# A change to a kernel

A Trainium2 kernel in raw Bass. Each change is traced through the code before it is run; then its result is given, and at the end why.

## The inputs

From the reference program:

~~~python
kernel_name = 'mk_gnn_resnorm_d4_gnn_r16_5ad15f'
~~~

The reference program's inputs, by name, type and shape:

~~~text
x: float32 [3125, 128]
src: int32 [103125]
dst: int32 [103125]
edge_weight: float32 [103125]
L0_gnn_Wq: float32 [128, 128]
L0_gnn_bq: float32 [128]
L0_gnn_Wk: float32 [128, 128]
L0_gnn_bk: float32 [128]
L0_gnn_Wv: float32 [128, 128]
L0_gnn_bv: float32 [128]
L0_gnn_Wo: float32 [128, 128]
L0_gnn_bo: float32 [128]
L0_gnn_ln1_g: float32 [128]
L0_gnn_ln1_b: float32 [128]
L0_gnn_W1: float32 [128, 512]
L0_gnn_b1: float32 [512]
L0_gnn_W2: float32 [512, 128]
L0_gnn_b2: float32 [128]
L0_gnn_ln2_g: float32 [128]
L0_gnn_ln2_b: float32 [128]
L1_gnn_W_self: float32 [2, 128, 128]
L1_gnn_b_self: float32 [2, 128]
L1_gnn_W_neigh: float32 [2, 128, 128]
L1_gnn_b_neigh: float32 [2, 128]
L1_gnn_layer_bias: float32 [2, 128]
L1_gnn_W_agg: float32 [128, 128]
L1_gnn_b_agg: float32 [128]
L2_gnn_W1l: float32 [128, 128]
L2_gnn_b1l: float32 [128]
L2_gnn_W1r: float32 [128, 128]
L2_gnn_b1r: float32 [128]
L2_gnn_a1: float32 [4, 32]
L2_gnn_c1: float32 [128]
L2_gnn_g1: float32 [128]
L2_gnn_be1: float32 [128]
L2_gnn_W2l: float32 [128, 128]
L2_gnn_b2l: float32 [128]
L2_gnn_W2r: float32 [128, 128]
L2_gnn_b2r: float32 [128]
L2_gnn_a2: float32 [4, 32]
L2_gnn_c2: float32 [128]
L2_gnn_g2: float32 [128]
L2_gnn_be2: float32 [128]
L2_gnn_W3l: float32 [128, 128]
L2_gnn_b3l: float32 [128]
L2_gnn_W3r: float32 [128, 128]
L2_gnn_b3r: float32 [128]
L2_gnn_a3: float32 [1, 128]
L2_gnn_c3: float32 [128]
L2_gnn_g3: float32 [128]
L2_gnn_be3: float32 [128]
L3_gnn_W: float32 [128, 128]
L3_gnn_b: float32 [128]
L3_gnn_gamma: float32 [128]
L3_gnn_beta: float32 [128]
~~~

## The kernel

This version passes the check below. Parts that the changes do not touch are left out, as marked.

~~~python
from contextlib import ExitStack
import concourse.bass as bass
import concourse.mybir as mybir
F32 = mybir.dt.float32
I32 = mybir.dt.int32
ALU = mybir.AluOpType
ACT = mybir.ActivationFunctionType
BF16 = mybir.dt.bfloat16
X_AXIS = mybir.AxisListType.X
P = 128
N_NODES = 3125
N_EDGES = 103125
D = 128
BLOCKS = -(-N_NODES // P)
# ... lines 15 to 23 left out
BODY = 16
TURNS = -(-(CHUNKS + BLOCKS - 1) // BODY)
STEPS = TURNS * BODY
# ... lines 27 to 35 left out
EDGES_PER_ROW = CHUNKS + 2
# ... lines 37 to 71 left out
PORTION = 32
PORTIONS = STEPS // PORTION
# ... lines 74 to 83 left out
RING_PORTIONS = 3
# ... lines 85 to 89 left out
        self.sem, self.base = sem, 0
    def at(self, n):
        return n + self.base
    def advance(self, n):
        self.base += n
class Builder:
    def __init__(self, nc, ctx, ins, out):
        self.nc, self.ctx, self.ins, self.out = nc, ctx, ins, out
        self.counts = {}
        self.names = 0
    def sb(self, ctx, name, shape, dt=F32, side="left"):
        self.names += 1
        return ctx.enter_context(self.nc.sbuf_tensor(f"{name}_{self.names}", shape, dt, side=side))
# ... lines 103 to 107 left out
    def count(self, name):
        if name not in self.counts:
            self.counts[name] = Count(self.ctx.enter_context(self.nc.semaphore(f"s_{name}")))
        return self.counts[name]
# ... lines 112 to 115 left out
        self.eng, self.count, self.n = eng, count, 0
# ... lines 117 to 134 left out
        self.ordered = {e: order_of(e) for e in ("tensor", "vector", "scalar", "sync")}
# ... lines 136 to 173 left out
        for i, (step, g) in enumerate(self.ordered["vector"]):
# ... lines 175 to 182 left out
        (name, e, after, emit), g = self.ordered["tensor"][at]
# ... lines 184 to 188 left out
        for at in self.of_group[self.groups[-1]]:
# ... lines 190 to 200 left out
def grp(t, g, width=WIDE):
# ... lines 202 to 236 left out
def add_step(name, dst, a, b, after, op=ALU.add):
# ... lines 238 to 248 left out
def layernorm_steps(B, name, dst, src, after, gamma=None, beta=None):
# ... lines 250 to 260 left out
        return eng.activation(grp(rs, g, GROUP), var, ACT.Sqrt, bias=B.eps[:, 0:1])
# ... lines 262 to 316 left out
        self.B, self.tab, self.dst_f, self.step_f, self.ones = B, tab, dst_f, step_f, ones
# ... lines 318 to 325 left out
        self.before, self.after = B.sb(ctx, "before", [P, P]), B.sb(ctx, "after", [P, P])
# ... lines 327 to 352 left out
def sort_edges_if_needed(B, order):
    nc = B.nc
    tab, keys, counters, placed = order.tab, order.keys, order.counters, order.placed
    flag, before, after, edge_p, zero = order.flag, order.before, order.after, order.edge_p, order.zero
    token, wait_holder = B.count("sort_token").sem, B.count("sort_wait_holder").sem
    moved_in = [B.count(f"sort_moved{j}").sem for j in range(5)]
    with ExitStack() as ctx:
# ... lines 360 to 362 left out
        key, count, rank, total, later, place = (
            B.sb(ctx, n, [P, 1]) for n in ("key", "count", "rank", "total", "later", "place"))
# ... lines 365 to 416 left out
        def program(which):
            def run(eng):
                unsorted = eng.value_load(flag[0:1, 0:1], min_val=0, max_val=1)
                with eng.If(unsorted):
                    if which == "vector":
                        eng.sem_inc(token, 1)
                    at = 1
                    for moved, (steps, turns) in zip(moved_in, phases):
                        per = sum(n for _, n, _ in steps)
                        moves_per = sum(16 for e, _, _ in steps if e == "gpsimd")
                        def turn(c):
                            done, m = at, 0
                            for e, n, emit in steps:
                                if e == which:
                                    eng.wait_ge(token, c * per + done)
                                if e == which == "gpsimd":
                                    eng.sem_inc(wait_holder, 1)
# ... lines 434 to 436 left out
                                    eng.sem_inc(token, 1)
# ... lines 438 to 462 left out
        before = "xt"
# ... lines 464 to 472 left out
def lay_out_edges(B, queries):
# ... lines 474 to 479 left out
    B.keys = B.dram("keys", [L + 2, 1])
    keys = B.keys.tensor
    flat = {"src": ins["src"], "dst": ins["dst"], "w": ins["edge_weight"]}
    with ExitStack() as ctx:
# ... lines 484 to 538 left out
        with nc.Block() as block:
            @block.sync
            def _(eng):
# ... lines 542 to 550 left out
                for q, (k, t) in enumerate(full.items()):
                    whole = bass.AP(tensor=tab[k].tensor, offset=0, ap=[[EDGES_PER_ROW, P], [1, EDGES_PER_ROW]])
                    eng.dma_start(whole, t[:, :]).then_inc(kept[q].sem, 16)
# ... lines 554 to 637 left out
        B.tab = tab
# ... lines 639 to 693 left out
class BlockRegisters:
    def __init__(self, B, eng, groups):
        self.B, self.eng = B, eng
        self.regs = [eng.alloc_register(f"block{B.fresh()}") for q in range(groups)]
    def load(self, first, groups, n):
        regs = self.regs[first:first + groups]
        self.eng.load(regs, self.B.blocks[0:1, bass.ds(n * GROUP, groups * GROUP)].bitcast(I32))
        return [self.eng.snap(r, donate=True, min_val=0, max_val=(1 << 30) - 1) for r in regs]
    def held(self, at):
        return self.eng.snap(self.regs[at], min_val=0, max_val=(1 << 30) - 1)
# ... lines 704 to 708 left out
def gather_rows(B, eng, slots, table, width, s, sems):
    eng.indirect_dma_start(slots[:, s * width:(s + 1) * width], None, table,
                           bass.IndirectOffsetOnAxis(ap=B.index_ring[:, s:s + 1], axis=0)
                           ).then_inc(sems[s].sem, 16)
def clear_sums(B, eng):
    for b in range(8):
        eng.matmul(B.bank(b), B.zeros[:, 0:P], B.zeros[:, :], start=True, stop=True, skip_group_check=True)
class AdjacencySteps:
    def __init__(self, B, ctx):
        self.lo, self.at, self.w = (B.sb(ctx, n, [P, A_PAD]) for n in ("adj_lo", "adj_at", "adj_w"))
# ... lines 719 to 723 left out
def lay_out_adjacency(B, A, free):
# ... lines 725 to 730 left out
    with ExitStack() as ctx:
        first_i = B.sb(ctx, "first_i", [P, 1], I32)
# ... lines 733 to 735 left out
        target_i = B.sb(ctx, "target_i", [P, TARGETS], I32)
        window_i = B.sb(ctx, "window_i", [P, TARGETS], I32)
        step_i = B.sb(ctx, "a_step_i", [P, A_COLS], I32)
        iota_i = B.sb(ctx, "a_iota_i", [P, SPAN], I32)
        target, window_no, row_f, start_f = (B.sb(ctx, n, [P, TARGETS]) for n in ("target", "window_no", "row_f", "start_f"))
        row_i, start_i = (B.sb(ctx, n, [P, TARGETS], I32) for n in ("a_row_i", "a_start_i"))
        hay = B.sb(ctx, "hay", [P, TARGETS, EDGES_PER_ROW], I32)
# ... lines 743 to 745 left out
        chunk_i = B.sb(ctx, "a_chunk_i", [P, A_COLS], I32)
        rows = {k: B.sb(ctx, "a_rows_" + k, [P, A_COLS, P], F32 if k == "w" else I32) for k in B.tab}
        hi_i, lo_i = (B.sb(ctx, n, [P, A_COLS, P], I32) for n in ("hi_i", "lo_i"))
        at, lo, dst = (B.sb(ctx, n, [P, A_COLS, P]) for n in ("a_at", "a_lo", "a_dst"))
        w_row, last, fin, tmp, read = (free[0:1, j * A_PAD:(j + 1) * A_PAD] for j in range(5))
        spare_i = B.sb(ctx, "spare_i", [1, A_STEPS // 2], I32)
        spare = B.sb(ctx, "spare", [1, A_STEPS // 2])
        w_int, fin_int, part_int = (B.sb(ctx, n, [1, A_PAD], I32) for n in ("w_int", "fin_int", "part_int"))
        with nc.Block() as block:
# ... lines 755 to 772 left out
            def _(eng):
# ... lines 774 to 797 left out
                link(eng.tensor_scalar(start_i[:, :], start_i[:, :], 7, None, ALU.arith_shift_right))
# ... lines 799 to 825 left out
        with nc.Block() as block:
# ... lines 827 to 836 left out
            def _(eng):
# ... lines 838 to 847 left out
                link(eng.tensor_scalar(bank_int[:, :], part_int[:, :], 1, None, ALU.arith_shift_right))
# ... lines 849 to 851 left out
                def slot(out, of, ahead, n=A_PAD):
                    link(eng.tensor_scalar(tmp[:, 0:n], of[:, 0:n], float(ahead), None, ALU.add))
                    link(eng.tensor_scalar(part_int[:, 0:n], tmp[:, 0:n], float(DIVIDE_BY_SLOTS), None, ALU.mult))
                    link(eng.tensor_scalar(part_int[:, 0:n], part_int[:, 0:n], 16, None, ALU.arith_shift_right))
# ... lines 856 to 877 left out
                link(eng.tensor_scalar(part_int[:, :], w_int[:, :], BLOCK_WINDOWS.bit_length() - 1, None, ALU.arith_shift_right))
# ... lines 879 to 885 left out
                link(eng.tensor_scalar(part_int[:, 0:BLOCKS - 1], part_int[:, 0:BLOCKS - 1], 1, None, ALU.arith_shift_right))
# ... lines 887 to 890 left out
                link(eng.tensor_scalar(hi_i[:, :, :], rows["src"][:, :, :], 7, None, ALU.arith_shift_right))
# ... lines 892 to 895 left out
                link(eng.tensor_tensor(dst[:, :, :], rows["dst"][:, :, :], window[:, :].rearrange(
                    "p (c o) -> p c o", o=1).to_broadcast([P, A_COLS, P]), ALU.subtract))
# ... lines 898 to 929 left out
def dot_scores_and_adjacency(B, A, table, heads, queries, logits, loads):
    nc = B.nc
    width = 2 * D
    dim = D // heads
    with ExitStack() as ctx:
        rows = B.sb(ctx, "rows", [P, RING_STEPS * width])
# ... lines 936 to 940 left out
        at = B.sb(ctx, "at_hot", [P, A_HOTS, A_GROUP, SPAN])
# ... lines 942 to 946 left out
        hots, weighed, summed, copied, room, stored = (
            B.count("adj_" + n) for n in ("hots", "weighed", "summed", "copied", "room", "stored"))
        wait_holder = B.count("wait_holder")
        def group_rows(q, lo_col):
            return rows[:, q * GROUP * width:(q + 1) * GROUP * width].rearrange(
                "p (k w) -> p k w", w=width)[:, :, lo_col:lo_col + D]
        def steps_of(t, n, k):
            return t[:, bass.ds(n * A_GROUP + k, 2)].rearrange("p (k o) -> p k o", o=1)
        with nc.Block() as block:
            @block.gpsimd
            def _(eng):
                with eng.Fori(0, RING_TURNS) as i:
                    for h in range(RING_GROUPS // 2):
                        eng.wait_ge(index.sem, index.at(h + 1) + i * (RING_GROUPS // 2))
                        for q in range(2 * h, 2 * h + 2):
                            eng.wait_ge(kept[q].sem, kept[q].at(0) + i * 16)
                            eng.sem_inc(wait_holder.sem, 1)
                            for s in range(q * GROUP, (q + 1) * GROUP):
                                gather_rows(B, eng, rows, table, width, s, landed)
            @block.sync
            def _(eng):
                eng.sem_inc(room.sem, 2)
# ... lines 969 to 971 left out
                with eng.Fori(0, BLOCKS) as b:
                    eng.load(end, A.end_table[0:1, bass.ds(b, 1)])
                    eng.wait_ge(copied.sem, eng.snap(end, min_val=1, max_val=A_STEPS // 2) + copied.at(A_SLOTS))
                    eng.dma_start(B.adj[bass.ds(b * P, P), :].rearrange("p (h d) -> p h d", d=P),
                                  lines[:, :, bass.ds((b % 2) * P, P)]).then_inc(stored.sem, 16)
                    eng.wait_ge(stored.sem, stored.at(16) + b * 16)
                    eng.sem_inc(room.sem, 1)
# ... lines 979 to 983 left out
            def _(eng):
# ... lines 985 to 1007 left out
                with eng.Fori(0, RING_TURNS) as i:
                    for q in range(RING_GROUPS):
                        n = i * RING_GROUPS + q
                        if q % 2 == 0:
# ... lines 1012 to 1014 left out
                            eng.load(regs[q // 2], A.evac_table[0:1, bass.ds(pair * (A_TURN // 2), A_TURN // 2)].bitcast(I32))
                            twos = [eng.snap(r, donate=True, min_val=0, max_val=(1 << 31) - 1) for r in regs[q // 2]]
                            eng.reg_alu(need, twos[0] // NEED_FIELD, 31, ALU.bitwise_and)
                            eng.wait_ge(room.sem, eng.snap(need, min_val=0, max_val=BLOCKS - 1) + (room.at(0) + 1))
# ... lines 1019 to 1024 left out
                        for k in range(A_PAIRS):
# ... lines 1026 to 1029 left out
                            read = field(twos[j // 2], 16 * (j % 2) + READ_FIELD.bit_length() - 1, 8, A_SLOTS - 1, 512) + A_BANK * 512
# ... lines 1031 to 1040 left out
            def _(eng):
                eng.sem_inc(zed.sem, RING_GROUPS * 2)
                def make_adjacency_hots(n, slot):
                    eng.wait_ge(summed.sem, summed.at(A_PAIRS) + n * A_PAIRS)
                    for k in range(0, A_GROUP, 2):
                        ins = eng.tensor_tensor(at[:, slot, k:k + 2, :],
                                                A.iota[:, :].rearrange("p (o n) -> p o n", o=1).to_broadcast([P, 2, SPAN]),
                                                steps_of(A.at, n, k).to_broadcast([P, 2, SPAN]), ALU.is_equal)
# ... lines 1049 to 1069 left out
            def _(eng):
                eng.sem_inc(asked.sem, 2)
                eng.sem_inc(summed.sem, A_HOTS * A_PAIRS)
                eng.sem_inc(copied.sem, A_SLOTS)
# ... lines 1074 to 1077 left out
                with eng.Fori(0, RING_TURNS) as i:
                    for q in range(RING_GROUPS):
                        n = i * RING_GROUPS + q
                        if q % 2 == 0:
                            pair = i * (RING_GROUPS // 2) + q // 2
                            eng.load(regs[q // 2], A.pe_table[0:1, bass.ds(pair * A_TURN, A_TURN)].bitcast(I32))
                            slots = [eng.snap(r, donate=True, min_val=0, max_val=(1 << 31) - 1) for r in regs[q // 2]]
# ... lines 1085 to 1094 left out
                        for k in range(A_GROUP):
                            j = (q % 2) * A_GROUP + k
                            if k % 2 == 0:
                                eng.wait_ge(copied.sem, copied.at(2 + k // 2) + n * A_PAIRS)
                                after = field(slots[j // 4], 8 * (j % 4) + 4, 8, A_SLOTS - 1, 512) + A_BANK * 512
                                eng.matmul(B.ps[:, bass.ds(after + SPAN, 8)], B.zeros[:, 0:P], B.zeros[:, 0:8],
# ... lines 1101 to 1125 left out
        stored.advance(16 * BLOCKS)
# ... lines 1127 to 1143 left out
class AdjacencyPieces:
    def __init__(self, B, ctx, side="left", groups=range(GROUPS)):
        self.B, self.groups = B, list(groups)
# ... lines 1147 to 1150 left out
    def width(self, g):
        return min(GROUP, BLOCKS - g * GROUP)
    def fetch(self, eng, n):
        g, c = self.order[n]
        adj = self.B.adj.rearrange("(b p) (h d) -> p b h d", p=P, d=P)
        eng.dma_start(self.tile[:, n % RING, 0:self.width(g), :, :],
                      adj[:, g * GROUP:g * GROUP + self.width(g), c * HI_PIECE:(c + 1) * HI_PIECE, :]
# ... lines 1158 to 1161 left out
def adjacency_pass(B, x, pieces, beside=None, then=None):
    nc = B.nc
    loaded, used = pieces.loaded, pieces.used
    with nc.Block() as block:
# ... lines 1166 to 1173 left out
        def _(eng):
            eng.matmul(B.bank(GROUPS - 1), B.zeros[:, 0:P], B.zeros[:, :], start=True, stop=True, skip_group_check=True)
            for n, (g, c) in enumerate(pieces.order):
                eng.wait_ge(loaded[n % RING].sem, loaded[n % RING].at(16 * (n // RING + 1)))
                for h in range(HI_PIECE):
                    b = c * HI_PIECE + h
                    ins = eng.matmul(B.ps[:, g * WIDE:g * WIDE + pieces.width(g) * P], x[:, b * D:(b + 1) * D],
                                     pieces.tile[:, n % RING, 0:pieces.width(g), h, :],
# ... lines 1182 to 1194 left out
            block.vector(then.program("vector"))
    for r in range(RING):
        loaded[r].advance(16 * len(range(r, len(pieces.order), RING)))
    used.advance(len(pieces.order))
    if then:
# ... lines 1200 to 1206 stand in the diff
        self.rows_of_layers = [(wt["a"], wt["lin"]) for wt in gat.weights.values()]
        self.B, self.turned, self.biases, self.loads = B, turned, biases, loads
        assert len(turned) == 5 and len(biases) == 4
        self.ve, self.pe, self.dma, self.stored, self.turn, self.copied, self.summed = (
            B.count("portion_" + n) for n in ("ve", "pe", "dma", "stored", "turn", "copied", "summed"))
# ... lines 1212 to 1217 left out
        self.flag_row = B.sb(ctx, "flag_row", [PORTIONS, 2, PORTION])
        self.both = B.sb(ctx, "both", [PORTIONS, PORTION])
        self.rows = gat.xl[0:PORTIONS, keys + 2 * P:keys + 2 * P + ROW_WIDE]
        self.zero = B.sb(ctx, "p_zero", [P, BLOCKS])
        self.first = B.sb(ctx, "first_local", [1, PORTIONS])
        self.tot, self.end, self.lane, self.step = (B.sb(ctx, "node_" + n, [P, BLOCKS]) for n in ("tot", "end", "lane", "step"))
        self.end_i, self.part_i = (B.sb(ctx, "node_" + n, [P, BLOCKS], I32) for n in ("end_i", "part_i"))
    def bank(self, lo, n):
        return self.B.ps[:, self.BANK * 512 + lo:self.BANK * 512 + lo + n]
    def tensor(self, eng, n):
        B = self.B
# ... lines 1229 to 1235 left out
        if n == self.COUNT_AFTER:
# ... lines 1237 to 1240 left out
            eng.matmul(self.bank(2 * P, PORTIONS), self.ones[0:1, :], self.first[:, :], start=True, stop=True).then_inc(self.pe.sem, 1)
    def scalar(self, eng):
        B, ve, dma, stored = self.B, self.ve, self.dma, self.stored
        eng.wait_ge(ve.sem, ve.at(1))
        for c in range(STEP_COLS):
            m = min(P, STEPS - c * P)
# ... lines 1247 to 1252 left out
        for f in range(2):
            eng.dma_start(self.flags[f:f + 1, :].rearrange("o (c p) -> p (o c)", p=P), self.flag[:, f, :],
                          allow_slow_non_contiguous=True).then_inc(stored.sem, 16)
        eng.wait_ge(stored.sem, stored.at(32))
        eng.dma_start(self.flag_row[:, :, :], bass.AP(tensor=self.flags.tensor, offset=0,
                                                      ap=[[PORTION, PORTIONS], [STEPS_PAD, 2], [1, PORTION]])).then_inc(dma.sem, 16)
        eng.wait_ge(ve.sem, ve.at(4))
        for c in range(STEP_COLS):
            m = min(P, STEPS - c * P)
            eng.dma_start(B.masks[c * P:c * P + m, :], self.masks[0:m, c, :]).then_inc(stored.sem, 16)
        eng.wait_ge(ve.sem, ve.at(self.LINKS))
        eng.dma_start(B.row_masks, self.rows[:, :]).then_inc(stored.sem, 16)
        eng.wait_ge(stored.sem, stored.at(16 * (2 + STEP_COLS + 1)))
        self.loads.wait(eng)
    def vector(self, eng):
        B, ve, dma, pe = self.B, self.ve, self.dma, self.pe
        kr, masks, flag, rows, both = self.kr, self.masks, self.flag, self.rows, self.both
        tot, end, end_i, part_i = self.tot, self.end, self.end_i, self.part_i
        link = Chain(eng, ve)
# ... lines 1272 to 1279 left out
        link(eng.tensor_copy(self.first[:, :], B.edge_local[0:1, 0:STEPS].rearrange("p (j s) -> p j s", s=PORTION)[:, :, 0]))
        eng.wait_ge(dma.sem, dma.at(16 * STEP_COLS))
        here = kr[:, :, 1:P + 1]
        head = kr[:, :, 1:2].to_broadcast([P, STEP_COLS, P])
        tail = kr[:, :, P:P + 1].to_broadcast([P, STEP_COLS, P])
# ... lines 1285 to 1295 left out
        link(eng.tensor_tensor(end[:, :], end[:, :], tot[:, :], ALU.subtract))
        link(eng.tensor_tensor(end[:, :], end[:, :], self.bank(0, BLOCKS), ALU.add))
        link(eng.tensor_scalar(end_i[:, :], end[:, :], -1.0, 0.0, ALU.add, ALU.max))
        link(eng.tensor_scalar(part_i[:, :], end_i[:, :], P - 1, None, ALU.bitwise_and))
        link(eng.tensor_scalar(self.lane[:, :], part_i[:, :], float(STEPS), None, ALU.mult))
# ... lines 1301 to 1306 stand in the diff
        eng.wait_ge(dma.sem, dma.at(16 * (STEP_COLS + 1)))
        go, through = self.flag_row[:, 0, :], self.flag_row[:, 1, :]
        each_head = both[:, :].rearrange("p (o s) -> p o s", o=1).to_broadcast([PORTIONS, MOST_HEADS, PORTION])
        def heads_at(at):
            return rows[:, at:at + MOST_HEADS * OPEN].rearrange("p (h s) -> p h s", h=MOST_HEADS)
# ... lines 1312 to 1314 left out
        link(eng.tensor_copy(rows[:, GO_SUM_AT:GO_SUM_AT + PORTION], go))
        link(eng.tensor_scalar(heads_at(FWD_AT)[:, :, 1:OPEN], each_head, -1.0, BIG, ALU.add, ALU.mult))
        link(eng.tensor_scalar(rows[:, GO_FWD_AT:GO_FWD_AT + PORTION], go, -1.0, BIG, ALU.add, ALU.mult))
        link(eng.tensor_scalar(rows[:, GO_BWD_AT:GO_BWD_AT + PORTION - 1], go[:, 1:PORTION], -1.0, BIG, ALU.add, ALU.mult))
        link(eng.memset(both[:, PORTION - 1:PORTION], 0.0))
        link(eng.tensor_tensor(both[:, 0:PORTION - 1], go[:, 1:PORTION], through[:, 0:PORTION - 1], ALU.mult))
        link(eng.tensor_scalar(heads_at(BWD_AT)[:, :, 0:PORTION - 1], each_head[:, :, 0:PORTION - 1], -1.0, BIG, ALU.add, ALU.mult))
# ... lines 1322 to 1329 left out
        assert link.n == self.LINKS
    def done(self):
        self.ve.advance(self.LINKS)
        self.pe.advance(1)
        self.dma.advance(16 * (STEP_COLS + 1))
        self.stored.advance(16 * (2 + STEP_COLS + 1))
# ... lines 1336 to 1339 left out
def gat_pass(B, table, heads, att, xt, xl, own, w_r, b_r, make_end):
    nc = B.nc
    dim = D // heads
    R = heads * PORTION
# ... lines 1344 to 1348 left out
    with ExitStack() as ctx:
        rows = B.sb(ctx, "rows", [P, RING_PORTIONS, PORTION_GROUPS, GROUP * LINE])
        index = B.sb(ctx, "index", [P, RING_PORTIONS, PORTION], I32)
# ... lines 1352 to 1354 left out
        lg = B.sb(ctx, "logits", [P, RING_PORTIONS, P])
        hot = B.sb(ctx, "vhot", [P, MIXES, WIDE])
        mix = B.sb(ctx, "mix", [P, MIXES, WIDE])
        mask = B.sb(ctx, "mask", [P, RING_PORTIONS, MASK_WIDE])
        row_mask = B.sb(ctx, "row_mask", [1, RING_PORTIONS, ROW_WIDE])
# ... lines 1360 to 1365 left out
        kept_max = B.sb(ctx, "kept_max", [P, RING_PORTIONS, PORTION, 2, 4])
# ... lines 1367 to 1371 left out
        landed = [B.count(f"gather{g}") for g in range(RING_PORTIONS * PORTION_GROUPS)]
        local_in = [B.count(f"local{h}") for h in range(LOCALS // FETCHED)]
        masks_in = [B.count(f"masks{h}") for h in range(RING_PORTIONS)]
        asked_index, hot_made, asked, zed, reduced = (
            B.count("gat_" + n) for n in ("index", "hot", "asked", "zed", "reduced"))
        soft, turned, kept, stored = (B.count("gat_" + n) for n in ("soft", "turned", "kept", "stored"))
        hot_v, mixed, used, moved, blank = (B.count("gat_" + n) for n in ("hot_v", "mixed", "used", "moved", "blank"))
        wait_holder = B.count("wait_holder")
        picked = [B.count(f"gat_picked{half}") for half in range(2)]
        end = make_end(z[:, :, :].rearrange("p s w -> p (s w)"), hot)
        targets, of_nodes = (B.count("gat_" + n) for n in ("targets", "of_nodes"))
        NODE_OPS = 5
        def node_op(g, k):
            return g * NODE_OPS + k
        def run_portions(eng, emit):
# ... lines 1387 to 1390 left out
            with eng.Fori(0, PORTIONS // RING_PORTIONS) as i:
                emit(i * RING_PORTIONS + 2, 2, i, True, True)
                emit(i * RING_PORTIONS + 3, 0, i + 1, True, True)
                emit(i * RING_PORTIONS + 4, 1, i + 1, True, True)
            emit(PORTIONS, 2, PORTIONS // RING_PORTIONS, False, True)
            emit(PORTIONS + 1, 0, PORTIONS // RING_PORTIONS + 1, False, False)
# ... lines 1397 to 1402 left out
        def bank_after(four, shift, banks):
            return ((four // (1 << (shift + 2)) + banks) % SUM_BANKS).with_bounds(min_val=0, max_val=SUM_BANKS - 1) * 512
# ... lines 1405 to 1410 left out
        def row_of(slot, at, n):
            return row_mask[:, slot, at:at + n].rearrange("p (o s) -> p o s", o=1).to_broadcast([1, heads, n])
# ... lines 1413 to 1416 left out
        with nc.Block() as block:
            @block.gpsimd
            def _(eng):
                def portion(p, slot, turn, scored, weighed):
# ... lines 1421 to 1423 left out
                    for q in range(PORTION_GROUPS):
                        eng.wait_ge(mixed.sem, mixed.at(1 + q) + p * PORTION_GROUPS)
                        eng.sem_inc(wait_holder.sem, 1)
                        for k in range(GROUP):
                            s = q * GROUP + k
                            eng.indirect_dma_start(rows[:, slot, q, k * LINE:(k + 1) * LINE], None, table,
# ... lines 1430 to 1437 stand in the diff
            def _(eng):
                eng.sem_inc(stored.sem, 16 * RING_PORTIONS)
                def fetch(n, ring):
                    if not (isinstance(n, int) and n < LOCALS):
                        eng.wait_ge(hot_made.sem, hot_made.at(FETCHED - LOCALS) + n)
# ... lines 1443 to 1445 left out
                def fetch_masks(p, slot):
                    if not isinstance(p, int):
                        eng.wait_ge(soft.sem, soft.at(-OPS) + p * OPS)
                    for h in range(heads):
                        eng.dma_start(mask[h * PORTION:(h + 1) * PORTION, slot, :],
                                      B.masks[bass.ds(p * PORTION, PORTION), :]).then_inc(masks_in[slot].sem, 16)
                    eng.dma_start(row_mask[:, slot, :], B.row_masks[bass.ds(p, 1), :]).then_inc(masks_in[slot].sem, 16)
                def store_maxima(j, of):
                    eng.wait_ge(kept.sem, kept.at(KEPT) + j * KEPT)
                    eng.dma_start(B.maxima.rearrange("(l s) c -> l s c", s=STEPS)[:, bass.ds(j * PORTION, PORTION), :],
                                  kept_max[:, of, :, :, :].rearrange("p s j h -> p s (j h)")).then_inc(stored.sem, 16)
                def portion(p, slot, turn, scored, weighed):
                    if scored:
                        for q in range(PORTION_GROUPS):
                            if q % FETCHED == 0:
                                fetch(p * PORTION_GROUPS + q, q % LOCALS)
                            if q == 2 and not (isinstance(p, int) and p < 2):
                                store_maxima(p - 2, (slot - 2) % RING_PORTIONS)
                            if q == 4:
                                fetch_masks(p, slot)
                    elif weighed:
                        fetch(STEP_GROUPS, STEP_GROUPS % LOCALS)
                        for j in (p - 2, p - 1):
                            store_maxima(j, j % RING_PORTIONS)
                run_portions(eng, portion)
                eng.wait_ge(stored.sem, stored.at(16 * (RING_PORTIONS + PORTIONS)))
                end.sync(eng)
            @block.scalar
            def _(eng):
                def ask(p, slot):
                    eng.activation(index[:, slot, :], B.edge_src[:, bass.ds(p * PORTION, PORTION)], ACT.Copy).then_inc(asked_index.sem, 1)
                def make_hot(v, m):
                    eng.wait_ge(used.sem, used.at(1) + m)
# ... lines 1479 to 1490 left out
                def portion(p, slot, turn, scored, weighed):
                    for q in range(PORTION_GROUPS):
# ... lines 1493 to 1495 left out
                        if scored and q == 0:
                            eng.wait_ge(zed.sem, zed.at(1) + n)
                            ask(p + 2, (slot + 2) % RING_PORTIONS)
# ... lines 1499 to 1502 left out
                        if weighed and q == 3:
                            bank = turned_in(3)
                            eng.wait_ge(turned.sem, turned.at(4 - TURNED) + p * TURNED)
                            eng.wait_ge(mixed.sem, mixed.at(RING_PORTIONS * PORTION_GROUPS - PORTION_GROUPS) + p * PORTION_GROUPS)
                            eng.activation(row_s[:, :, 1:OPEN], by_head(bank[0:1, P:P + R]), ACT.Copy)
                            eng.activation(alpha[:, :], bank[:, 0:R], ACT.Copy).then_inc(kept.sem, 1)
                        if weighed and q == 5:
                            bank = turned_in(5)
                            eng.wait_ge(stored.sem, stored.at(0) + p * 16)
                            eng.wait_ge(turned.sem, turned.at(6 - TURNED) + p * TURNED)
                            to = kept_max[:, (slot - 1) % RING_PORTIONS, :, :, 0:heads].rearrange("p s j h -> p j h s")
# ... lines 1514 to 1525 left out
                moved_blocks = [BlockRegisters(B, eng, PORTION_GROUPS) for h in range(RING_PORTIONS)]
# ... lines 1527 to 1533 left out
            def _(eng):
                first_block = [eng.alloc_register(f"first{B.fresh()}") for h in range(RING_PORTIONS)]
# ... lines 1536 to 1542 left out
                eng.memset(row_b[:, :, PORTION:OPEN], -BIG)
# ... lines 1544 to 1546 left out
                eng.sem_inc(soft.sem, OPS)
                eng.sem_inc(zed.sem, 1)
                eng.sem_inc(mixed.sem, RING_PORTIONS * PORTION_GROUPS)
# ... lines 1550 to 1552 left out
                def portion(p, slot, turn, scored, weighed):
                    other = (slot - 1) % RING_PORTIONS
                    soft_n = [0]
                    def link(ins):
                        soft_n[0] += 1
                        ins.then_inc(soft.sem, 1)
                        eng.wait_ge(soft.sem, soft.at(soft_n[0]) + p * OPS)
# ... lines 1560 to 1571 left out
                    def take_ends():
# ... lines 1573 to 1575 left out
                        link(eng.tensor_copy(row_b[:, :, 0:PORTION], by_head(bank[0:1, P:P + R])))
                    def carry_maxima():
# ... lines 1578 to 1580 left out
                        link(eng.tensor_tensor(by_head(carry_row[:, 0, 0:R]), open_f[:, :, 0:PORTION], row_of(other, GO_FWD_AT, PORTION), ALU.add))
                        link(eng.tensor_tensor(by_head(carry_row[:, 1, 0:R]), open_b[:, :, 1:OPEN], row_of(other, GO_BWD_AT, PORTION), ALU.add))
                        link(eng.tensor_tensor(newest[:, :], open_b[:, :, 0], row_f[:, :, 0], ALU.max))
                        link(eng.tensor_tensor(newest[:, :], row_f[:, :, 0], newest[:, :], ALU.subtract))
                        link(eng.tensor_copy(row_f[:, :, 0], open_f[:, :, PORTION]))
# ... lines 1586 to 1589 left out
                    def maxima():
# ... lines 1591 to 1598 left out
                    def carry_sums():
# ... lines 1600 to 1602 left out
                        link(eng.tensor_tensor(by_head(carry_row[:, 2, 0:R]), open_s[:, :, 0:PORTION], row_of(other, GO_SUM_AT, PORTION), ALU.mult))
                        link(eng.tensor_copy(sum_before[:, :], open_s[:, :, PORTION]))
                    def rescale():
# ... lines 1606 to 1611 left out
                        eng.load([first_block[slot]], B.blocks[0:1, bass.ds(j * PORTION, GROUP)].bitcast(I32))
                        of_block = field(eng.snap(first_block[slot], donate=True, min_val=0, max_val=(1 << 30) - 1), 0, 4 * SUM_BANKS, 4 * SUM_BANKS - 1)
                        sums = B.ps[:, bass.ds(of_block * D, D)].rearrange("p (h d) -> p h d", h=heads)
                        eng.wait_ge(used.sem, used.at(MIXES - PORTION_GROUPS) + p * PORTION_GROUPS)
                        link(eng.tensor_tensor(sums, sums, scale[:, :].rearrange("p (h o) -> p h o", o=1).to_broadcast([P, heads, dim]),
# ... lines 1617 to 1621 left out
                    def weigh(v, m, of):
                        eng.wait_ge(used.sem, used.at(1) + m)
                        weights = in_portion(alpha[:, :], v).rearrange("p s (h o) -> p s h o", o=1)
                        for k in range(0, GROUP, GROUP // 2):
                            half = slice(k, k + GROUP // 2)
                            ins = eng.tensor_tensor(over_groups(mix[:, v % MIXES, :])[:, half, :].rearrange("p k (h d) -> p k h d", h=heads),
                                                    lined(rows[:, of, v, :])[:, half, 0:D].rearrange("p k (h d) -> p k h d", h=heads),
                                                    weights[:, half, :, :].to_broadcast([P, GROUP // 2, heads, dim]), ALU.mult)
                        ins.then_inc(mixed.sem, 1)
                    early = {1: take_ends, 2: take_carry, 4: rescale}
                    late = (scan_maxima, carry_maxima, maxima, carry_sums, add_totals)
                    for q in range(PORTION_GROUPS):
                        n = p * PORTION_GROUPS + q
                        zz = z[:, q % 2, :]
                        if scored:
# ... lines 1637 to 1641 left out
                            a = att[:, :].rearrange("p (o d) -> p o d", o=1).to_broadcast([P, GROUP // 2, D])
# ... lines 1643 to 1659 left out
                        if summed(p, q, 1):
                            back = 1 if q + 1 >= BEHIND - PORTION_GROUPS else 2
                            weigh((q + 1 - BEHIND) % PORTION_GROUPS, p * PORTION_GROUPS + (q + 1 - BEHIND), (slot - back) % RING_PORTIONS)
# ... lines 1663 to 1668 left out
                def node_targets():
                    done = [0]
                    def link(ins):
                        done[0] += 1
                        ins.then_inc(of_nodes.sem, 1)
                        eng.wait_ge(of_nodes.sem, of_nodes.at(done[0]))
                    row = b_r[:, :].rearrange("p (o d) -> p o d", o=1).to_broadcast([P, GROUP, D])
                    a = att[:, :].rearrange("p (o d) -> p o d", o=1).to_broadcast([P, GROUP, D])
# ... lines 1677 to 1696 left out
            def _(eng):
                eng.sem_inc(asked.sem, 2)
                eng.sem_inc(used.sem, MIXES)
                eng.sem_inc(moved.sem, 2)
# ... lines 1701 to 1707 left out
                for b in range(SUM_BANKS):
                    eng.matmul(B.bank(b), B.zeros[:, 0:P], B.zeros[:, :], start=True, stop=True, skip_group_check=True)
                blocks = BlockRegisters(B, eng, RING_PORTIONS * PORTION_GROUPS)
# ... lines 1711 to 1718 left out
                def portion(p, slot, turn, scored, weighed):
# ... lines 1720 to 1723 left out
                    def turn_logits():
                        at = (TURN_BANK + 0 % 2) * 512
                        eng.wait_ge(reduced.sem, reduced.at(0) + p * SCORED)
                        eng.transpose(B.ps[:, at:at + P], lg[:, (slot - 1) % RING_PORTIONS, :], B.ident[:, :]).then_inc(turned.sem, 1)
# ... lines 1728 to 1753 left out
                    def sum_up(v, m, four):
                        eng.wait_ge(hot_v.sem, hot_v.at(2) + m * 2)
                        eng.wait_ge(mixed.sem, mixed.at(RING_PORTIONS * PORTION_GROUPS + 1) + m)
                        eng.matmul(B.ps[:, bass.ds(bank_after(four, 0, 1), 8)], B.zeros[:, 0:P], B.zeros[:, 0:8],
# ... lines 1758 to 1768 left out
                    def ring_at(ahead):
                        return (slot * PORTION_GROUPS + ahead) % (RING_PORTIONS * PORTION_GROUPS)
# ... lines 1771 to 1796 left out
        for t in range(RING_PORTIONS):
            turns = len(range(t, PORTIONS, RING_PORTIONS))
# ... lines 1799 to 1803 left out
        asked_index.advance(PORTIONS + 2)
        hot_made.advance(ASKED_FOR)
        asked.advance(STEP_GROUPS + 3)
        zed.advance(STEP_GROUPS + 1)
        reduced.advance(SCORED * PORTIONS)
        soft.advance(OPS * (PORTIONS + 1))
        turned.advance(TURNED * PORTIONS)
        kept.advance(KEPT * PORTIONS)
        stored.advance(16 * (RING_PORTIONS + PORTIONS))
        hot_v.advance(2 * STEP_GROUPS)
        mixed.advance(STEP_GROUPS + RING_PORTIONS * PORTION_GROUPS)
        used.advance(STEP_GROUPS + MIXES)
        moved.advance(STEP_GROUPS + 3)
        blank.advance(1)
        end.done()
        targets.advance(GROUPS)
        of_nodes.advance(NODE_OPS * GROUPS)
class LastWeights:
    LINKS = 11
    def __init__(self, B, ctx, heads, own):
        self.B, self.heads, self.own = B, heads, own
# ... lines 1825 to 1837 left out
    def vector(self, eng):
        B, heads, own = self.B, self.heads, self.own
        we, ws, top, tot, new, none = self.we, self.ws, self.top, self.tot, self.new, self.none
        link = Chain(eng, self.small)
# ... lines 1842 to 1844 left out
        for half, (lo, hi) in enumerate(((0, HALVES[0][1] * GROUP), (HALVES[1][0] * GROUP, BLOCKS))):
            eng.wait_ge(self.picked[half].sem, self.picked[half].at(16 * (hi - lo)))
            has = B.has_edges[:, lo:hi].rearrange("p (b o) -> p b o", o=1).to_broadcast([P, hi - lo, heads])
            eng.tensor_tensor(B.extra_sums[:, lo:hi, 0:heads], B.got[:, lo:hi, 0, 0:heads], has, ALU.mult)
            link(eng.tensor_tensor(B.extra_sums[:, lo:hi, heads:2 * heads], B.got[:, lo:hi, 1, 0:heads], has, ALU.mult))
        link(eng.tensor_tensor(by_node(top), extras(B, heads, 2 * heads),
                               none[:, :].rearrange("p (b o) -> p b o", o=1).to_broadcast([P, BLOCKS_PAD, heads]), ALU.add))
# ... lines 1852 to 1860 left out
        assert link.n == self.LINKS
    def done(self):
        for half, blocks in enumerate((HALVES[0][1] * GROUP, BLOCKS - HALVES[1][0] * GROUP)):
            self.picked[half].advance(16 * blocks)
        self.small.advance(self.LINKS)
        self.exps.advance(1)
class NextTable:
    SMALL = 9
    def __init__(self, B, scratch, products, wt, following, heads, own, next_heads, xl, h, table):
        self.B, self.wt, self.following, self.heads, self.own, self.xl, self.h, self.table = B, wt, following, heads, own, xl, h, table
# ... lines 1871 to 1876 left out
        self.small, self.exps, self.vec, self.root, self.normed, self.turned, self.kept, self.made, self.stored = (
# ... lines 1878 to 1886 left out
    def sync(self, eng):
        for g in range(GROUPS):
            eng.wait_ge(self.vec.sem, self.vec.at(self.place["lin", g]))
            eng.dma_start(node_rows(self.table, 0, LINE)[:, g * GROUP:(g + 1) * GROUP, :], lined(grp(self.xl, g, GROUP * LINE))
                          ).then_inc(self.stored.sem, 16)
        eng.wait_ge(self.stored.sem, self.stored.at(16 * GROUPS))
    def scalar(self, eng):
        B, wt, h, heads, place = self.B, self.wt, self.h, self.heads, self.place
# ... lines 1895 to 1914 left out
        eng.activation(grp(self.h, g), self.B.bank(g), ACT.Relu, scale=self.wt["g_col"][:, 0:1], bias=self.wt["be_col"][:, 0:1]
                       ).then_inc(self.kept.sem, 1)
    def vector(self, eng):
        B, wt, following, heads, own, xl, h = self.B, self.wt, self.following, self.heads, self.own, self.xl, self.h
# ... lines 1919 to 1925 left out
        def link(ins):
            n[0] += 1
            ins.then_inc(small.sem, 1)
            eng.wait_ge(small.sem, small.at(n[0]))
# ... lines 1930 to 1935 left out
        def smalls(half, lo, hi):
# ... lines 1937 to 1939 left out
            has = B.has_edges[:, lo:last].rearrange("p (b o) -> p b o", o=1).to_broadcast([P, last - lo, heads])
# ... lines 1941 to 1943 left out
            link(eng.tensor_tensor(by_block(top, lo, hi), B.extra_sums[:, lo:hi, heads:2 * heads],
                                   none[:, lo:hi].rearrange("p (b o) -> p b o", o=1).to_broadcast([P, hi - lo, heads]), ALU.add))
# ... lines 1946 to 1952 left out
            link(eng.tensor_tensor(w[:, :, at], w[:, :, at], tot[:, at].rearrange("p (o n) -> p o n", o=1).to_broadcast(
                [P, 2, (hi - lo) * heads]), ALU.mult))
            assert n[0] == SMALL * (half + 1)
        def weigh(dst, j, g):
            m = GROUP * heads
            f = grp(w[:, j, :], g, m).rearrange("p (m o) -> p m o", o=1).to_broadcast([P, m, dim])
            rows = grp(dst, g).rearrange("p (m d) -> p m d", m=m)
            return eng.tensor_tensor(rows, rows, f, ALU.mult)
        def add_row(g, src, row):
            r = row[:, :].rearrange("p (o d) -> p o d", o=1).to_broadcast([P, GROUP, D])
            return over_groups(src), r
        def sums(a, b):
            for g in range(a, b):
                did(weigh(h, 0, g), ("e", g))
            for g in range(a, b):
                lines = row_part(xl, g).rearrange("p k (h d) -> p k h d", h=heads)
                own_weight = grp(w[:, 1, :], g, GROUP * heads).rearrange("p (k h o) -> p k h o", k=GROUP, o=1)
                did(eng.tensor_tensor(lines, lines, own_weight.to_broadcast([P, GROUP, heads, dim]), ALU.mult), ("s", g))
# ... lines 1971 to 2022 left out
        B, h = self.B, self.h
# ... lines 2024 to 2040 left out
    def done(self):
# ... lines 2042 to 2047 left out
        self.stored.advance(16 * GROUPS)
        for c in (self.normed, self.turned, self.kept, self.made):
            c.advance(GROUPS)
def segment_softmax(B, heads, scale, logits, extra):
# ... lines 2052 to 2054 left out
    per_slice = STEPS // slices
# ... lines 2056 to 2060 left out
    with ExitStack() as ctx:
# ... lines 2062 to 2079 left out
        lg = logits[:, 0:STEPS * heads].rearrange("p (s t h) -> p t h s", s=slices, h=heads)
# ... lines 2081 to 2200 left out
def value_pass(B, heads, extra, extra_width):
    nc = B.nc
    dim = D // heads
    with ExitStack() as ctx:
# ... lines 2205 to 2218 left out
        with nc.Block() as block:
# ... lines 2220 to 2251 left out
            def _(eng):
                eng.memset(B.extra_sums[:, :, :], 1.0)
                eng.memset(parts[:, :, :, :], 0.0).then_inc(blank.sem, 1)
                eng.sem_inc(mixed.sem, BODY_GROUPS)
                with eng.Fori(0, TURNS) as i:
                    for q in range(BODY_GROUPS):
# ... lines 2258 to 2261 left out
                        f = extra[:, bass.ds(n * (GROUP * EXTRA), GROUP * EXTRA)].rearrange(
                            "p (k c) -> p k c", c=EXTRA)[:, :, 0:heads].rearrange(
                            "p k (h o) -> p k h o", o=1).to_broadcast([P, GROUP, heads, dim])
# ... lines 2265 to 2268 left out
            def _(eng):
                eng.sem_inc(used.sem, BODY_GROUPS)
                clear_sums(B, eng)
                blocks = BlockRegisters(B, eng, BODY_GROUPS)
                with eng.Fori(0, TURNS) as i:
                    fours = blocks.load(0, BODY_GROUPS, i * BODY_GROUPS)
                    for q in range(BODY_GROUPS):
                        n = i * BODY_GROUPS + q
                        eng.wait_ge(split.sem, split.at(2) + n * 2)
                        eng.matmul(B.bank(7)[:, 0:8], B.zeros[:, 0:P], B.zeros[:, 0:8], start=False, stop=True, skip_group_check=True)
# ... lines 2279 to 2317 left out
def attention_layer(B, queries, parts_ctx, allocate):
# ... lines 2319 to 2321 left out
    with ExitStack() as ctx:
# ... lines 2323 to 2331 left out
        with ExitStack() as ectx:
            logits = B.sb(ectx, "logits", [P, STEPS * heads])
# ... lines 2334 to 2338 left out
            extra = B.sb(ectx, "extra", [P, STEPS * EXTRA])
# ... lines 2340 to 2368 left out
        before = "ht"
# ... lines 2370 to 2375 left out
        second += [add_step("res2", agg, agg, tr, ["ff_b"])]
        second += layernorm_steps(B, "ln2", agg, agg, ["res2"], vec["ln2_g"], vec["ln2_b"])
        second += [add_step("res3", B.x, B.x, agg, ["ln2"])]
        second += layernorm_steps(B, "x", B.x, B.x, ["res3"])
        second += node_row_steps(B, "inv_row", inv_row, scratch, ones, B.inv_degree, ["ff_b"])
        second += transpose_steps(B, "xt", B.x, xt, ["x", "inv_row"])
        loads = Loads(B, gcn.pairs)
        def fetch(eng):
            gcn.pieces.fetch_first(eng)
            loads.issue(eng)
            loads.wait(eng)
        ones_made = B.count("row_ones")
        with B.nc.Block() as block:
            @block.vector
            def _(eng):
                eng.memset(ones[:, :], 1.0).then_inc(ones_made.sem, 1)
        ones_made.advance(1)
        OUT, FIRST, TURNED, INNER, SECOND = range(5)
# ... lines 2394 to 2396 left out
        node_sweeps(B, out, first, turned, inner, second, orders=orders, beside=fetch)
# ... lines 2398 to 2446 left out
        B.sums = self.sums[:, 0:(GROUPS + 1) * WIDE]
# ... lines 2448 to 2462 left out
def gatv2_layers(B, gat, table, last):
    xl, h, weights = gat.xl, gat.h, gat.weights
    for layer, heads in ((1, 4), (2, 4), (3, 1)):
        wt = weights[layer]
        with ExitStack() as lctx:
# ... lines 2468 to 2488 left out
            steps += [scale_heads_step("e", h, h, we, heads, []),
                      ("s", "vector", [], lambda eng, g: eng.tensor_tensor(
                          row_part(xl, g), row_part(xl, g),
                          grp(ws, g, GROUP).rearrange("p (k o) -> p k o", o=1).to_broadcast([P, GROUP, D]), ALU.mult)),
# ... lines 2493 to 2505 left out
        self.B, self.ctx = B, ctx
    def allocate(self):
        B, ctx = self.B, self.ctx
# ... lines 2509 to 2537 left out
    adjacency_pass(B, last.a, last.pieces, then=GroupSteps(B, steps + gelu + end, last.pieces))
def build(nc, ins, out):
    with ExitStack() as ctx:
        B = Builder(nc, ctx, ins, out)
        B.ps = ctx.enter_context(nc.psum_tensor("sums", [P, 8 * 512], F32))
        B.x = B.sb(ctx, "x", [P, GROUPS * WIDE])
        B.ident = B.sb(ctx, "ident", [P, P])
        B.zeros = B.sb(ctx, "zeros", [P, 512], mybir.dt.bfloat16)
        B.iota = B.sb(ctx, "iota", [P, P])
        B.eps = B.sb(ctx, "eps", [P, 1])
        B.part = B.sb(ctx, "part", [P, 3])
# ... lines 2549 to 2554 stand in the diff
        B.blocks = B.sb(ctx, "blocks", [1, STEPS_PAD], mybir.dt.uint8)
        B.ln_stats = B.sb(ctx, "ln_stats", [P, BLOCKS_PAD * 6])
        B.ln_mean_var = B.sb(ctx, "ln_mean_var", [P, BLOCKS_PAD * 2])
        B.ln_rstd = B.sb(ctx, "ln_rstd", [P, BLOCKS_PAD])
        B.degree, B.degree_1, B.inv_degree, B.root_degree = (
            B.sb(ctx, n, [P, BLOCKS_PAD]) for n in ("degree", "degree_1", "inv_degree", "root_degree"))
        B.extra_sums = B.sb(ctx, "extra_sums", [P, BLOCKS_PAD, EXTRA])
        B.spool = B.dram("spool", [STEP_GROUPS * P, WIDE])
        B.local_rows = B.dram("local_rows", [STEPS_PAD * P], BF16)
        B.adj = B.dram("adj", [BLOCKS * P, A_WIDE])
        B.masks = B.dram("masks", [STEPS, MASK_WIDE])
        B.row_masks = B.dram("row_masks", [PORTIONS, ROW_WIDE])
        B.maxima = B.dram("maxima", [P * STEPS, 8])
# ... lines 2568 to 2599 left out
~~~

## The check

Each version is built for the chip and then run in the instruction-level simulator with its race detector on. The run must end, and the outputs must be finite and agree with the reference within bounds. A version can fail by a data race, a semaphore race, a deadlock, NaN or inf, wrong values, a read of memory that it has not written, or a refusal by the build. The simulator fills memory that was never written with NaN and refuses most reads of bytes that still belong to an earlier tile. The race detector takes semaphore waits and drains, with what follows from them, as order. Queue order serves between TensorE's matmuls and transposes, except in the row-tile case below; on another engine it does not order a compute instruction's write after an earlier compute instruction's read, whatever the distance. It also counts as data races, when nothing orders them, two engines on one PSUM bank and 32-partition quadrant, reads included; two matmuls from different row tiles of one tiling mode into one bank and quadrant; and two Pool instructions in which different Q7 cores both read or both write the same 16 partitions, the cores being counted from each operand's start partition. A wait on an engine's compute instruction covers its earlier compute instructions. Most reads of SBUF or PSUM bytes last written under another tensor's name are refused, padding included.

## Change 1, to the kernel above

~~~diff
--- before.py
+++ after.py
@@ -1200,7 +1200,7 @@
         then.done()
 class BesideFirstPass:
     TURN_AFTER, LAST_TURN_AFTER, COUNT_AFTER = 0, 3, 8
-    LINKS = 30
+    LINKS = 33
     BANK = 7
     def __init__(self, B, ctx, gat, turned, biases):
         loads = Loads(B, gat.pairs)
@@ -1301,6 +1301,9 @@
         link(eng.tensor_scalar(part_i[:, :], end_i[:, :], 7, None, ALU.arith_shift_right))
         link(eng.tensor_tensor(self.step[:, :], part_i[:, :], B.iota[:, 0:BLOCKS], ALU.add))
         link(eng.tensor_tensor(B.node_at[:, :], self.step[:, :], self.lane[:, :], ALU.add))
+        link(eng.tensor_copy(B.last_store[:, :], self.step[:, :]))
+        link(eng.tensor_scalar(B.last_store[:, :], B.last_store[:, :], PORTION.bit_length() - 1, None, ALU.arith_shift_right))
+        link(eng.tensor_scalar(B.last_store[:, :], B.last_store[:, :], 16.0, 16.0, ALU.mult, ALU.add))
         link(eng.tensor_scalar(B.has_edges[:, :], B.degree[:, 0:BLOCKS], 0.5, None, ALU.is_ge))
         link(eng.tensor_scalar(B.first_hot[:, 0, :], self.bank(2 * P, PORTIONS), B.part[:, 0:1], None, ALU.is_equal))
         link(eng.tensor_scalar(B.first_hot[:, 1, :], B.first_hot[:, 0, :], -1.0, 1.0, ALU.mult, ALU.add))
@@ -1430,8 +1433,10 @@
                                                    bass.IndirectOffsetOnAxis(ap=index[:, slot, s:s + 1], axis=0)
                                                    ).then_inc(landed[slot * PORTION_GROUPS + q].sem, 16)
                 run_portions(eng, portion)
-                eng.wait_ge(stored.sem, stored.at(16 * (RING_PORTIONS + PORTIONS)))
                 for b in range(BLOCKS):
+                    last_store = eng.value_load(B.last_store[P - 1:P, b:b + 1], min_val=16, max_val=16 * PORTIONS)
+                    eng.wait_ge(stored.sem, last_store + stored.at(16 * RING_PORTIONS))
+                    eng.sem_inc(wait_holder.sem, 1)
                     eng.indirect_dma_start(B.got[:, b, :, :].rearrange("p j h -> p (j h)"), None, B.maxima,
                                            bass.IndirectOffsetOnAxis(ap=B.node_at[:, b:b + 1], axis=0)).then_inc(picked[b >= HALVES[1][0] * GROUP].sem, 16)
             @block.sync
@@ -2549,6 +2554,7 @@
         B.edge_src, B.edge_local = (B.sb(ctx, n, [P, STEPS_PAD]) for n in ("edge_src", "edge_local"))
         B.first_hot = B.sb(ctx, "first_hot", [P, 2, PORTIONS])
         B.node_at = B.sb(ctx, "node_at", [P, BLOCKS], I32)
+        B.last_store = B.sb(ctx, "last_store", [P, BLOCKS], I32)
         B.has_edges = B.sb(ctx, "has_edges", [P, BLOCKS])
         B.got = B.sb(ctx, "got", [P, BLOCKS, 2, 4])
         B.index_ring = B.sb(ctx, "index_ring", [P, RING_STEPS], I32)
~~~

### Trace

1. The diff, in order.
 - `LINKS` in `BesideFirstPass` goes from 30 to 33.
 - Three vector ops write `B.last_store` (I32, [P, BLOCKS]) after `B.node_at`.
 - In `gat_pass` the Pool program drops its one wait for all stores. For each block it loads `B.last_store[127, b]`, waits on `stored`, increments `wait_holder` and then gathers from `B.maxima`.
 - `build` adds `last_store`, 25*4 = 100 bytes per partition.

2. Count. Three `link(...)` calls are added, and 30+3 = 33 meets `assert link.n == self.LINKS`. The scalar wait `ve.at(self.LINKS)` moves with it, as does `self.ve.advance(self.LINKS)`. The waits at `ve.at(1)` and `ve.at(4)` name early links. Are those displaced? The new links follow the `end` and `lane` computation, far past link 4. Closed.

3. Values. CHUNKS = ceil(103125/128) = 806. 806+24 = 830, so TURNS = 52, STEPS = 832 and PORTIONS = 26. `step = (end_i >> 7) + b`. The copy turns whole fp32 values into I32 exactly. The shift is by `(32).bit_length()-1` = 5, on an I32 operand as in the neighbouring shifts. Then *16+16.
 - Step 0..31 gives 16.
 - Step 400 gives 12*16+16 = 208.
 - The last block on partition 127 has end_i = 103124, so 805+24 = 829, portion 25, value 416.
 The bounds 16 and 416 hold, and every value is exact in fp32. Each op waits for the previous one through `Chain`, so the in-place rewrites are ordered.

4. Is partition 127 the latest of its block? `end` is a running edge count, so it rises with the partition. Nodes without edges, padding nodes included, keep the preceding end. Hence every row named by `node_at[:, b]` has a step no later than partition 127's. The lines forming `tot` are left out, but `lane` and `step` use the same `end_i` as `last_store`.

5. Semaphore arithmetic. Sync begins with 16*3 = 48, and each `store_maxima(j)` adds 16. Portions 0..j need 48+16(j+1), and the new wait is `last_store + stored.at(48)`. For j=0 it is 64, for j=12 it is 256, for j=25 it is 464 = 16*(3+26), the old value. Later layers add the base through `at`. Does a lower threshold skip a store? Sync issues the stores in j order, and its last two come from the `elif weighed` branch. None waits on the Pool's final gathers, so no cycle appears.

6. Can increments of store j+1 fill in for store j? The Trainium skill's DMA page warns that two DMAs in flight on one semaphore can do so on silicon. The old Pool wait was for the total and was immune. The new one is partial. The scalar wait `stored.at(0) + p * 16` needs stores up to p-4. Store p-2 needs only `kept` from scalar portion p-1, and the scalar wait does not count it. That is the same partial wait on the same queue and semaphore, in a version for which the check reported no semaphore race. The silicon hazard remains real; the check appears to take these increments in queue order.

7. Gathers beside later stores. Block 0 may gather while stores of later portions write `B.maxima`. Store j writes rows `l*832 + 32j..32j+31`. The gather reads rows lane*832+step with step at most the awaited portion's last, so the rows are disjoint. A detector treating the source as the whole table would object; the printed lines do not settle that.

8. Does the wait hold the DMA? `wait_ge`, then `eng.sem_inc(wait_holder.sem, 1)`, then the indirect DMA: the form used before the other gathers of this Pool program. `B.got` is filled earlier than before; its visible readers wait on `picked` for 16 times the number of blocks in the half, and that count is unchanged. Readers from the previous layer belong to an earlier block.

9. Who writes `last_store` before `value_load`? The vector program of the first adjacency pass, under that name, ahead of the gat blocks, as for `node_at`. The load is one I32 element at partition 127 for the Pool sequencer. Other loads use partition 0; nothing printed ties them to it. The unrolled loop makes 25 loads per layer, while the tensor program already allocates 24 registers per layer. The register limit is not printed. Space grows by 100 bytes, and the total cannot be formed.

10. Forecast. No certain fault was found. The riskiest access is the gather of block b against stores still in flight. It is closed by `eng.wait_ge(stored.sem, last_store + stored.at(16 * RING_PORTIONS))` with disjoint rows. What remains possible is a data race through conservative tracking of the indirect source, then the shared semaphore. A pass is the more likely result.

Verdict before the run: it passes the check (chance of passing: 66 in 100).

### Result

The version failed with a semaphore race.

~~~text
SemaphoreRace: SP (I-9777) increments semaphore 231:s_gat_stored from 448 to 464 and is not ordered after Pool (I-9538)'s wait for it >= 448, which can be met by SP (I-9775) (incremented it to 448) and also by this update: on hardware the wait may pass after either.
~~~

## Trying a fix

Step 6 raised the shared count but took the check to accept it. The message concerns the tail. From base 0, store `j` brings `s_gat_stored` to 48+16(j+1): I-9775 is store 24 (448), I-9777 store 25 (464). At `p` = 26 the `elif weighed` loop issues them with only a `kept` wait between, and `kept` follows stores up to 22. Neither that nor the Pool wait orders 464 after 448, so store 25 can help meet the Pool's wait for 448, which the new `last_store` wait introduced; the old one wanted the full 464. A repair can order each store's increment after the preceding one. `store_maxima` serves every call, steady portions included, whose order likely rests on left-out waits.

~~~diff
--- before.py
+++ after.py
@@ -1458,4 +1458,5 @@
                 def store_maxima(j, of):
                     eng.wait_ge(kept.sem, kept.at(KEPT) + j * KEPT)
+                    eng.wait_ge(stored.sem, stored.at(16 * RING_PORTIONS) + j * 16)
                     eng.dma_start(B.maxima.rearrange("(l s) c -> l s c", s=STEPS)[:, bass.ds(j * PORTION, PORTION), :],
                                   kept_max[:, of, :, :, :].rearrange("p s j h -> p s (j h)")).then_inc(stored.sem, 16)
~~~

Before store `j`, Sync waits for 48+16j, which is its own 48 plus all earlier stores. Store 25 therefore follows the increment to 448, and every partial Pool or scalar wait is covered. For `j` = 0 the 48 is already there, and no store waits on its own completion, so no cycle arises. No count or space changes. What remains is a data race between a gather from `B.maxima` and a later store, if rows are tracked coarsely; a pass is likelier. Chance of passing: 80 in 100.

The patched version passed the check.

The run confirms that the race ends when each store waits for all earlier ones; the patched version was not run on a chip. The wait in `store_maxima` is a cure. It gives up the overlap of any two stores and keeps the early gathers. That the steady portions already had their order from left-out waits was a guess, so the run does not show whether they needed the new wait. A wait for the earlier stores in the `elif weighed` loop alone was not tried.

## Why change 1 failed

The check takes semaphore waits and drains, with what follows from them, as order, and none of these orders the increments of the last two stores. An increment that the wait did not count is harmless if it is ordered after the wait or after the increments that the wait counted. The Trainium skill's DMA page gives the chip's side: early engine completions of a later DMA fill the count, so rows could be gathered before they land. Before the change, Pool asked for the layer's full total, which needs every store.

The trace in hindsight. Step 6 went wrong. It cited the page's warning and then closed with "the check appears to take these increments in queue order". A DMA may be spread over engines between which nothing is ordered, so the queue does not order the two increments. The step leaned on the passing scalar wait `stored.at(0) + p * 16`. That wait is partial too, and the printed lines do not show why it was not reported, so it could not clear a new wait on another engine.

The printed `for j in (p - 2, p - 1)` showed the unordered pair beforehand. Step 5 had noted those two stores and asked only about a skipped store and a cycle. Step 10 repeated the error of step 6: it called the gather of block b "closed" by the partial wait on `stored`, although that wait can pass before the awaited store has landed. It did name the shared semaphore as a remaining risk, but only second.

Steps 7 and 10 named a possible data race on `B.maxima`. The patched version still allows early gathers beside later stores, and no race was reported there. The counts in steps 2, 3 and 5 hold.

To carry over. When a wait for the full total of a DMA semaphore becomes a wait for part of it, check that each later increment of that semaphore is ordered after the wait, or after the increments that the wait counts. A later DMA may be in flight at the wait if the second holds, as in the patched version. A similar wait that passes elsewhere does not show this.
